# Limiting how many result-row gathers are outstanding on the GpSimd queue in the shared-expert pass

A Trainium2 kernel in raw Bass, reviewed for correctness before it was run.

## The reference

~~~python
import numpy as np
import jax
import jax.numpy as jnp
def _softmax(x, axis=-1):
    return jax.nn.softmax(x, axis=axis)
def _gelu(x):
    return jax.nn.gelu(x, approximate=True)
def _silu(x):
    return jax.nn.silu(x)
def _sigmoid(x):
    return jax.nn.sigmoid(x)
def _layernorm(x, axis=-1, eps=1e-05):
    m = jnp.mean(x, axis=axis, keepdims=True)
    v = jnp.var(x, axis=axis, keepdims=True)
    return (x - m) / jnp.sqrt(v + eps)
def _scatter_add(tgt, idx, src, axis=0):
    return tgt.at[idx].add(src)
def _segment_sum(src, seg, n):
    return jax.ops.segment_sum(src, seg, n)
kernel_name = 'mk_recurrent_d2_jaxref_r8_05c400'
def setup_inputs(seed: int=0):
    np.random.seed(seed)
    _w = jnp.asarray
    def _L0_attn_setup():
        import jax, jax.numpy as jnp
        import numpy as np
        D_MODEL, D_QKV, N_HEADS = (128, 64, 16)
        key = jax.random.key(seed)
        k_x, k_qkv, k_out = jax.random.split(key, 3)
        X = jax.random.normal(k_x, (2, 256, D_MODEL), dtype=jnp.float32)
        W_qkv = jax.random.normal(k_qkv, (D_MODEL, 3 * D_QKV * N_HEADS), dtype=jnp.float32) * D_MODEL ** (-0.5)
        W_out = jax.random.normal(k_out, (D_QKV * N_HEADS, D_MODEL), dtype=jnp.float32) * (D_QKV * N_HEADS) ** (-0.5)
        return {'X': X, 'W_qkv': W_qkv, 'W_out': W_out}
    _L0_attn_in = _L0_attn_setup()
    def _L0_ffn_setup():
        import jax, jax.numpy as jnp
        import numpy as np
        TOP_K = 2
        def _mlp(x, w_fc, w_proj):
            return jnp.square(jax.nn.relu(x @ w_fc.T)) @ w_proj.T
        key = jax.random.key(seed)
        ks = jax.random.split(key, 6)
        B, S, D, E = (4, 256, 128, 8)
        d_ff = 4 * D
        x = jax.random.normal(ks[0], (B, S, D), dtype=jnp.float32)
        router_w = jax.random.normal(ks[1], (E, D), dtype=jnp.float32) * 0.02
        w_fc = jax.random.normal(ks[2], (E, d_ff, D), dtype=jnp.float32) * 0.02
        w_proj = jax.random.normal(ks[3], (E, D, d_ff), dtype=jnp.float32) * 0.02
        shared_fc = jax.random.normal(ks[4], (d_ff, D), dtype=jnp.float32) * 0.02
        shared_proj = jax.random.normal(ks[5], (D, d_ff), dtype=jnp.float32) * 0.02
        return {'x': x, 'router_w': router_w, 'w_fc': w_fc, 'w_proj': w_proj, 'shared_fc': shared_fc, 'shared_proj': shared_proj}
    _L0_ffn_in = _L0_ffn_setup()
    def _L1_attn_setup():
        import jax, jax.numpy as jnp
        import numpy as np
        EPS = 1e-06
        def _rmsnorm(x, w):
            x32 = x.astype(jnp.float32)
            n = x32 * jax.lax.rsqrt(jnp.mean(x32 * x32, axis=-1, keepdims=True) + EPS)
            return n.astype(x.dtype) * w
        def _reference_tuple_inner(u, dt, A, Bmat, C, D, norm_w):
            u = _rmsnorm(u, norm_w)
            Bsz, T, _ = u.shape
            dts = jax.nn.sigmoid(dt)
            a = jnp.exp(-dts * jnp.abs(A))
            t = jnp.arange(T, dtype=jnp.float32)
            h = dts[:, None] * a[:, None] ** t[None, :]
            u_proj = jnp.einsum('bti,is->bst', u, Bmat)
            k = jnp.flip(h, axis=1)[:, None, :]
            x = jax.lax.conv_general_dilated(u_proj, k, window_strides=(1,), padding=[(T - 1, T - 1)], dimension_numbers=('NCW', 'OIW', 'NCW'), feature_group_count=u_proj.shape[1])[:, :, :T]
            x = jnp.transpose(x, (0, 2, 1))
            y = jnp.einsum('bts,so->bto', x, C) + D
            return (y, x[:, -1])
        key = jax.random.key(seed)
        ks = jax.random.split(key, 8)
        I, S, O = (128, 64, 128)
        Bsz, T = (4, 256)
        return {'u': jax.random.normal(ks[0], (Bsz, T, I), dtype=jnp.float32), 'dt': jax.random.normal(ks[1], (S,), dtype=jnp.float32), 'A': jax.random.normal(ks[2], (S,), dtype=jnp.float32), 'Bmat': jax.random.normal(ks[3], (I, S), dtype=jnp.float32) / np.sqrt(S), 'C': jax.random.normal(ks[4], (S, O), dtype=jnp.float32) / np.sqrt(S), 'D': jax.random.normal(ks[5], (O,), dtype=jnp.float32), 'norm_w': jnp.ones((I,), dtype=jnp.float32)}
    _L1_attn_in = _L1_attn_setup()
    def _L1_ffn_setup():
        import jax, jax.numpy as jnp
        import numpy as np
        BLOCK = 16
        _GRID = jnp.array([0.0, 0.5, 1.0, 1.5, 2.0, 3.0, 4.0, 6.0], dtype=jnp.float32)
        _MID = jnp.array([0.25, 0.75, 1.25, 1.75, 2.5, 3.5, 5.0], dtype=jnp.float32)
        def fp4_quant_dequant(x):
            shape = x.shape
            xb = x.reshape(shape[:-1] + (shape[-1] // BLOCK, BLOCK))
            scale = jnp.max(jnp.abs(xb), axis=-1, keepdims=True) / 6.0
            scale = jnp.maximum(scale, jnp.float32(1e-12))
            xn = xb / scale
            idx = jnp.searchsorted(_MID, jnp.abs(xn))
            q = _GRID[idx] * jnp.sign(xn) * scale
            return q.reshape(shape)
        def fp4_linear(x, w):
            xq = fp4_quant_dequant(x)
            wq = fp4_quant_dequant(w)
            return jnp.einsum('bsk,nk->bsn', xq, wq)
        key = jax.random.key(seed)
        k1, k2, k3, k4 = jax.random.split(key, 4)
        H, I = (128, 352)
        x = jax.random.normal(k1, (4, 512, H), dtype=jnp.float32)
        w_gate = jax.random.normal(k2, (I, H), dtype=jnp.float32) * 0.02
        w_up = jax.random.normal(k3, (I, H), dtype=jnp.float32) * 0.02
        w_down = jax.random.normal(k4, (H, I), dtype=jnp.float32) * 0.02
        return {'x': x, 'w_gate': w_gate, 'w_up': w_up, 'w_down': w_down}
    _L1_ffn_in = _L1_ffn_setup()
    _d = {'L0_attn_X': _L0_attn_in['X'], 'L0_attn_W_qkv': _L0_attn_in['W_qkv'], 'L0_attn_W_out': _L0_attn_in['W_out'], 'L0_ffn_router_w': _L0_ffn_in['router_w'], 'L0_ffn_w_fc': _L0_ffn_in['w_fc'], 'L0_ffn_w_proj': _L0_ffn_in['w_proj'], 'L0_ffn_shared_fc': _L0_ffn_in['shared_fc'], 'L0_ffn_shared_proj': _L0_ffn_in['shared_proj'], 'L1_attn_dt': _L1_attn_in['dt'], 'L1_attn_A': _L1_attn_in['A'], 'L1_attn_Bmat': _L1_attn_in['Bmat'], 'L1_attn_C': _L1_attn_in['C'], 'L1_attn_D': _L1_attn_in['D'], 'L1_attn_norm_w': _L1_attn_in['norm_w'], 'L1_ffn_w_gate': _L1_ffn_in['w_gate'], 'L1_ffn_w_up': _L1_ffn_in['w_up'], 'L1_ffn_w_down': _L1_ffn_in['w_down']}
    _x0 = _d['L0_attn_X']
    _d['L0_attn_X'] = jax.random.normal(jax.random.fold_in(jax.random.key(seed), 1), (4, 1024, 128), dtype=_x0.dtype)
    del _x0
    return _d
def reference(L0_attn_X, L0_attn_W_qkv, L0_attn_W_out, L0_ffn_router_w, L0_ffn_w_fc, L0_ffn_w_proj, L0_ffn_shared_fc, L0_ffn_shared_proj, L1_attn_dt, L1_attn_A, L1_attn_Bmat, L1_attn_C, L1_attn_D, L1_attn_norm_w, L1_ffn_w_gate, L1_ffn_w_up, L1_ffn_w_down):
    def _L0_attn_ref(X, W_qkv, W_out):
        import jax, jax.numpy as jnp
        import numpy as np
        D_MODEL, D_QKV, N_HEADS = (128, 64, 16)
        b, s, _ = X.shape
        h, d = (N_HEADS, D_QKV)
        scale = d ** 0.5
        qkv = X @ W_qkv
        qkv = qkv.reshape(b, s, h, d, 3)
        q, k, v = (qkv[..., 0], qkv[..., 1], qkv[..., 2])
        scores = jnp.einsum('bqhd,bkhd->bhqk', q, k) / scale
        weights = jax.nn.softmax(scores, axis=-1)
        attn = jnp.einsum('bhqk,bkhd->bqhd', weights, v)
        return attn.reshape(b, s, h * d) @ W_out
    def _L0_ffn_ref(x, router_w, w_fc, w_proj, shared_fc, shared_proj):
        import jax, jax.numpy as jnp
        import numpy as np
        TOP_K = 2
        def _mlp(x, w_fc, w_proj):
            return jnp.square(jax.nn.relu(x @ w_fc.T)) @ w_proj.T
        B, S, D = x.shape
        E = router_w.shape[0]
        T = B * S
        flat = x.reshape(T, D)
        logits = flat @ router_w.T
        probs = jax.nn.softmax(logits.astype(jnp.float32), axis=-1)
        topk_p, topk_i = jax.lax.top_k(probs, TOP_K)
        topk_w = (topk_p / jnp.maximum(topk_p.sum(-1, keepdims=True), 1e-09)).astype(flat.dtype)
        combine = jnp.zeros((T, E), dtype=flat.dtype)
        combine = combine.at[jnp.arange(T)[:, None], topk_i].add(topk_w)
        out = jnp.zeros_like(flat)
        for e in range(E):
            out = out + _mlp(flat, w_fc[e], w_proj[e]) * combine[:, e:e + 1]
        out = out + _mlp(flat, shared_fc, shared_proj)
        return out.reshape(B, S, D)
    def _L1_attn_ref(u, dt, A, Bmat, C, D, norm_w):
        import jax, jax.numpy as jnp
        import numpy as np
        EPS = 1e-06
        def _rmsnorm(x, w):
            x32 = x.astype(jnp.float32)
            n = x32 * jax.lax.rsqrt(jnp.mean(x32 * x32, axis=-1, keepdims=True) + EPS)
            return n.astype(x.dtype) * w
        def _reference_tuple_inner(u, dt, A, Bmat, C, D, norm_w):
            u = _rmsnorm(u, norm_w)
            Bsz, T, _ = u.shape
            dts = jax.nn.sigmoid(dt)
            a = jnp.exp(-dts * jnp.abs(A))
            t = jnp.arange(T, dtype=jnp.float32)
            h = dts[:, None] * a[:, None] ** t[None, :]
            u_proj = jnp.einsum('bti,is->bst', u, Bmat)
            k = jnp.flip(h, axis=1)[:, None, :]
            x = jax.lax.conv_general_dilated(u_proj, k, window_strides=(1,), padding=[(T - 1, T - 1)], dimension_numbers=('NCW', 'OIW', 'NCW'), feature_group_count=u_proj.shape[1])[:, :, :T]
            x = jnp.transpose(x, (0, 2, 1))
            y = jnp.einsum('bts,so->bto', x, C) + D
            return (y, x[:, -1])
        return _reference_tuple_inner(u, dt, A, Bmat, C, D, norm_w)[0]
    def _L1_ffn_ref(x, w_gate, w_up, w_down):
        import jax, jax.numpy as jnp
        import numpy as np
        BLOCK = 16
        _GRID = jnp.array([0.0, 0.5, 1.0, 1.5, 2.0, 3.0, 4.0, 6.0], dtype=jnp.float32)
        _MID = jnp.array([0.25, 0.75, 1.25, 1.75, 2.5, 3.5, 5.0], dtype=jnp.float32)
        def fp4_quant_dequant(x):
            shape = x.shape
            xb = x.reshape(shape[:-1] + (shape[-1] // BLOCK, BLOCK))
            scale = jnp.max(jnp.abs(xb), axis=-1, keepdims=True) / 6.0
            scale = jnp.maximum(scale, jnp.float32(1e-12))
            xn = xb / scale
            idx = jnp.searchsorted(_MID, jnp.abs(xn))
            q = _GRID[idx] * jnp.sign(xn) * scale
            return q.reshape(shape)
        def fp4_linear(x, w):
            xq = fp4_quant_dequant(x)
            wq = fp4_quant_dequant(w)
            return jnp.einsum('bsk,nk->bsn', xq, wq)
        gate = fp4_linear(x, w_gate)
        y = fp4_linear(x, w_up)
        h = jax.nn.silu(gate) * y
        return fp4_linear(h, w_down)
    x = L0_attn_X
    xn = _layernorm(x, axis=-1)
    s = _L0_attn_ref(xn, L0_attn_W_qkv, L0_attn_W_out)
    g = _silu(_L0_ffn_ref(xn, L0_ffn_router_w, L0_ffn_w_fc, L0_ffn_w_proj, L0_ffn_shared_fc, L0_ffn_shared_proj))
    x = x + s * g
    xn = _layernorm(x, axis=-1)
    s = _L1_attn_ref(xn, L1_attn_dt, L1_attn_A, L1_attn_Bmat, L1_attn_C, L1_attn_D, L1_attn_norm_w)
    g = _silu(_L1_ffn_ref(xn, L1_ffn_w_gate, L1_ffn_w_up, L1_ffn_w_down))
    x = x + s * g
    return x
_drawn_inputs = setup_inputs
def setup_inputs(seed=0):
    import zlib
    import numpy as np
    out = dict(_drawn_inputs(seed))
    spreads = {'L1_attn_norm_w': (1.0, 0.6)}
    factors = {'L0_attn_W_qkv': 8.0,
     'L0_attn_W_out': 8.0,
     'L0_ffn_router_w': 8.0,
     'L0_ffn_w_fc': 8.0,
     'L0_ffn_w_proj': 8.0,
     'L0_ffn_shared_fc': 8.0,
     'L0_ffn_shared_proj': 8.0,
     'L1_attn_dt': 8.0,
     'L1_attn_A': 8.0,
     'L1_attn_Bmat': 7.215,
     'L1_attn_C': 7.166,
     'L1_attn_D': 25.246,
     'L1_ffn_w_gate': 5.873,
     'L1_ffn_w_up': 5.74,
     'L1_ffn_w_down': 5.748}
    for name, (base, spread) in spreads.items():
        noise = np.random.default_rng([zlib.crc32(name.encode()), seed]).standard_normal(out[name].shape)
        drawn = base * np.exp(spread * noise) if base else spread * noise
        out[name] = jnp.asarray(drawn.astype(out[name].dtype))
    for name, factor in factors.items():
        out[name] = (out[name] * factor).astype(out[name].dtype)
    return out
~~~

## The kernel before

This version passed the check below.

Parts that the change does not touch are left out, as marked.

~~~python
import concourse.bass as bass
from concourse import mybir
from contextlib import ExitStack
F32 = mybir.dt.float32
F32R = mybir.dt.float32r
U32 = mybir.dt.uint32
ALU = mybir.AluOpType
ACT = mybir.ActivationFunctionType
AX = mybir.AxisListType
B, T, D = 4, 1024, 128
NT = B * T
P = 128
TILES = NT // P
TPB = T // P
CH = 512
NCH = NT // CH
H, DH = 16, 64
PAIRS = H // 2
NM = 8
K2R = DH + NM
NPR = 8
ADD0 = 8
E, FF = 8, 512
ROUTED = -(-(2 * NT // CH + E - 1) // 4) * 4
FT = FF // P
S = 64
INNER = 352
IB = [(0, 128), (128, 128), (256, 96)]
BLK = 16
LN_EPS = 1e-5
RMS_EPS = 1e-6
# ... lines 32 to 51 left out
def layer0_norm_and_router(nc, ctx, g):
# ... lines 53 to 71 left out
    iota8 = sb("iota8", [P, E], F32)
    before = sb("before", [P, P], F32)
    ones = sb("ln_ones", [P, P], F32)
    carry = sb("carry", [P, E, TILES], F32)
# ... lines 76 to 117 left out
    with nc.Block() as block:
        @block.sync
        def _(sp):
            for b in range(B):
                sp.dma_start(x_tok[:, tiles(b), :], g.inp["X"][b].rearrange("(n p) d -> p n d", p=P)).then_inc(x_in[b], 16)
                if b == 0:
                    for dst, src in ((g.ident, "ident_d"), (rw_raw, "router_wT"), (iota8, "iota8_d"), (before, "before_d"),
                                     (tile_no, "tile_no_d"), (row_no, "row_no_d")):
                        sp.dma_start(dst[:, :], g.inp[src]).then_inc(consts_in, 16)
# ... lines 127 to 203 left out
                v.wait_ge(lg_ready, b + 1)
                nc.vector.tensor_copy(logits[:, r, :].rearrange("p n e -> p (n e)"), ps_lg[b % 2][:, :]).then_inc(lg_done, 1)
                v.wait_ge(lg_done, b + 1)
                for t in range(b * TPB, (b + 1) * TPB):
                    ins = nc.vector.max(top[:, t, :], logits[:, t, :])
                step(ins)
                nc.vector.tensor_tensor(gap[:, r], top[:, r, 1], top[:, r, 0], ALU.subtract).then_inc(gap_done, 1)
                for t in range(b * TPB, (b + 1) * TPB):
                    ins = nc.vector.max_index(top_i[:, t, :], top[:, t, :], logits[:, t, :])
                step(ins)
                step(nc.vector.tensor_copy(top_f[:, r, :], top_i[:, r, 0:2]))
                for k in range(2):
                    ins = nc.vector.tensor_tensor(pick[k][:, r, :], io, top_f[:, r, k:k + 1].to_broadcast(wide), ALU.is_equal)
                step(ins)
                nc.vector.tensor_tensor(picks[:, r, :], pick[0][:, r, :], pick[1][:, r, :], ALU.add).then_inc(picks_done, 1)
            moments(0)
            v.wait_ge(consts_in, 7 * 16)
            nc.vector.tensor_copy(rw_hi[:, :], rw_raw[:, :]).then_inc(rw_done, 1)
            v.wait_ge(rw_done, 1)
            nc.vector.tensor_tensor(rw_lo[:, :], rw_raw[:, :], rw_hi[:, :].bitcast(F32), ALU.subtract).then_inc(rw_done, 1)
            normalise(0)
            moments(1)
            normalise(1)
            moments(2)
            low(0)
            normalise(2)
            moments(3)
            low(1)
            two_largest(0)
            normalise(3)
            low(2)
            two_largest(1)
            low(3)
            two_largest(2)
            two_largest(3)
            v.wait_ge(ratio_done, 1)
            step(nc.vector.tensor_scalar(total[:, :], ratio[:, :], 1.0, None, ALU.add))
            step(nc.vector.reciprocal(g.weight[:, 0, :], total[:, :]))
            step(nc.vector.tensor_tensor(g.weight[:, 1, :], g.weight[:, 0, :], ratio[:, :], ALU.mult))
            v.wait_ge(n_ready, 2)
            step(nc.vector.tensor_copy(in_tile[:, :, :], ps_n[1][:, :].rearrange("p (t e) -> p e t", e=E)))
            step(nc.vector.tensor_tensor_scan(up_to[:, :, :].rearrange("p e t -> p (e t)"), carry[:, :, :].rearrange("p e t -> p (e t)"),
                                              in_tile[:, :, :].rearrange("p e t -> p (e t)"), 0.0, ALU.mult, ALU.add))
            step(nc.vector.tensor_scalar(count[:, :], up_to[:, :, TILES - 1], float(CH - 1), None, ALU.add))
            step(nc.vector.tensor_scalar(count[:, :], count[:, :], CH.bit_length() - 1, None, ALU.logical_shift_right))
            step(nc.vector.tensor_copy(fills[:, :], count[:, :]))
            step(nc.vector.tensor_tensor_scan(ends[:, :], ones[:, 0:E], fills[:, :], 0.0, ALU.mult, ALU.add))
            step(nc.vector.tensor_tensor(starts[:, :], ends[:, :], fills[:, :], ALU.subtract))
            step(nc.vector.scalar_tensor_tensor(base[:, :, :], starts[:, :].unsqueeze(2).to_broadcast([P, E, TILES]), float(CH),
                                                up_to[:, :, :], ALU.mult, ALU.add))
            step(nc.vector.tensor_tensor(base[:, :, :], base[:, :, :], in_tile[:, :, :], ALU.subtract))
            step(nc.vector.tensor_tensor(row[:, :, :], ps_n[0][:, :].rearrange("p (t e) -> p t e", e=E),
                                         base[:, :, :].rearrange("p e t -> p t e"), ALU.add))
            for k in range(2):
                ins = nc.vector.tensor_tensor(mine[k][:, :, :], pick[k][:, :, :], row[:, :, :], ALU.mult)
            step(ins)
            for k in range(2):
                ins = nc.vector.tensor_reduce(pos_f[:, k, :], mine[k][:, :, :], AX.X, ALU.add)
            step(ins)
            step(nc.vector.tensor_copy(g.pos[:, :, :], pos_f[:, :, :]))
            step(nc.vector.tensor_tensor(past[:, :, :], tile_no[:, :].unsqueeze(2).to_broadcast([P, ROUTED, E]),
                                         ends[:, :].unsqueeze(1).to_broadcast([P, ROUTED, E]), ALU.is_ge))
            step(nc.vector.tensor_reduce(owner[:, :], past[:, :, :], AX.X, ALU.add))
            step(nc.vector.tensor_scalar(owner[:, :], owner[:, :], float(E - 1), float(P), ALU.min, ALU.mult))
            step(nc.vector.tensor_scalar(g.tile_w[:, :], owner[:, :], row_no[:, 0:1], None, ALU.add))
        @block.tensor
        def _(pe):
            def transposed(b):
                pe.wait_ge(xn_done, b + 1)
                if b >= 2:
                    pe.wait_ge(lo_done, b - 1)
                for t in range(TPB):
                    ins = nc.tensor.transpose(ps_t[b % 2][:, t * P:(t + 1) * P], x_tok[:, b * TPB + t, :], g.ident[:, :])
                ins.then_inc(xt_ready, 1)
            def router(b):
                pe.wait_ge(lo_done, b + 1)
                if b >= 2:
                    pe.wait_ge(lg_done, b - 1)
                for t in range(TPB):
                    tok = slice(b * T + t * P, b * T + (t + 1) * P)
                    out = ps_lg[b % 2][:, t * E:(t + 1) * E]
                    nc.tensor.matmul(out, g.xh[:, tok], rw_hi[:, :], start=True, stop=False)
                    nc.tensor.matmul(out, g.xh[:, tok], rw_lo[:, :], start=False, stop=False)
                    ins = nc.tensor.matmul(out, g.xl[:, tok], rw_hi[:, :], start=False, stop=True)
                ins.then_inc(lg_ready, 1)
            pe.wait_ge(consts_in, 7 * 16)
            pe.wait_ge(rw_done, 2)
            transposed(0)
            transposed(1)
            router(0)
            transposed(2)
            router(1)
            transposed(3)
            router(2)
            router(3)
            pe.wait_ge(picks_done, B)
            pe.wait_ge(mh_done, 2)
            ones_of = picks[:, :, :].rearrange("p t e -> p (t e)")
            nc.tensor.matmul(ps_n[0][:, :], before[:, :], ones_of, start=True, stop=True).then_inc(n_ready, 1)
            nc.tensor.matmul(ps_n[1][:, :], ones[:, :], ones_of, start=True, stop=True).then_inc(n_ready, 1)
def expert_tiles(nc, ctx, g, routed):
    sb, pb, sem = g.scope(ctx)
    tag = "r_" if routed else "s_"
    NTI = ROUTED if routed else NCH
    NS = 4
    NI = NTI // NS
    NB = NS * FT
    LAST = NI - 1
    LAG = 5
    SPLIT = 2
    NZ = 4
    NH = 8
    NO = 2
    NW = 2 if routed else 1
    NX = 2
    r = sb(tag + "relu", [P, NZ, CH], F32)
    r2 = sb(tag + "relu2", [P, NH, CH], F32)
    h_hi = sb(tag + "h_hi", [P, NH, CH], F32R)
    h_lo = sb(tag + "h_lo", [P, NH, CH], F32R)
    w_raw = [sb(f"{tag}w_raw{s}", [P, 2 * FF], F32) for s in range(NS if routed else 1)]
    w_hi = [sb(f"{tag}w_hi{s}", [P, 2 * FF], F32R) for s in range(NW)]
    w_lo = [sb(f"{tag}w_lo{s}", [P, 2 * FF], F32R) for s in range(NW)]
    if routed:
        w_row = [sb(f"{tag}w_row{s}", [P, 1], U32) for s in range(NS)]
        x_raw = [sb(f"{tag}x_raw{s}", [P, CH // P, D], F32) for s in range(NS)]
        x_hi = [sb(f"{tag}x_hi{s}", [P, CH], F32R) for s in range(NX)]
        x_lo = [sb(f"{tag}x_lo{s}", [P, CH], F32R) for s in range(NX)]
        oT = [sb(f"{tag}oT{s}", [P, CH], F32) for s in range(NO)]
        y_row = [sb(f"{tag}y_row{s}", [P, CH // P, D], F32) for s in range(NS)]
    else:
        oT_all = sb("s_oT", [P, NT], F32)
        y = [sb(f"y{k}", [P, TILES, D], F32) for k in range(2)]
    ps_z = [pb(f"{tag}ps_z{i}", [P, CH]) for i in range(NZ)]
    ps_o = [pb(f"{tag}ps_o{i}", [P, CH]) for i in range(NO)]
    ps_2 = pb(tag + "ps_2", [P, 2 * CH])
    ps_x, ps_y = ps_2[:, 0:CH], ps_2[:, CH:2 * CH]
    w_in = [sem(f"{tag}w_in{s}") for s in range(NS if routed else 1)]
    uphi_done = sem(tag + "uphi_done")
    dnhi_done = sem(tag + "dnhi_done")
    uplo_done = sem(tag + "uplo_done")
    dnlo_done = sem(tag + "dnlo_done")
    z_ready = sem(tag + "z_ready")
    relu_done = sem(tag + "relu_done")
    sq_done = sem(tag + "sq_done")
    hi_done = sem(tag + "hi_done")
    lo_done = sem(tag + "lo_done")
    down_done = sem(tag + "down_done")
    o_done = sem(tag + "o_done")
    y_ready = sem(tag + "y_ready")
    if routed:
        x_in = [sem(f"x_in{s}") for s in range(NS)]
        row_done = sem("row_done")
        xt_ready = sem("xt_ready")
        xhi_done = sem("xhi_done")
        xlo_done = sem("xlo_done")
        y_done = sem("y_done")
        y_out = [sem(f"y_out{s}") for s in range(NS)]
    else:
        y_in = [[sem(f"y_in{b}{k}") for k in range(2)] for b in range(B)]
        sum_step = sem("sum_step")
        sum_done = sem("sum_done")
        gate_done = sem("gate_done")
    def is_int(i, value):
        return isinstance(i, int) and i == value
    def near(i, k, n):
        if k < 0:
            return None if is_int(i, 0) else (i - 1, k + n)
        if k >= n:
            return None if is_int(i, LAST) else (i + 1, k - n)
        return i, k
    def tile(i, s):
        return near(i, s, NS)
    def blk(i, q):
        return near(i, q, NB)
    def turns(eng, body):
        body(0)
        if LAST > 1:
            with eng.Fori(1, LAST) as i:
                body(i)
        body(LAST)
    with nc.Block() as block:
        @block.sync
        def _(sp):
            if not routed:
                sp.dma_start(w_raw[0][:, :], g.inp["shared_d"]).then_inc(w_in[0], 16)
                return
            def load(i, s):
                sp.dma_start(x_raw[s][:, :, :], g.rows[bass.ds((i * NS + s) * CH, CH), :].rearrange("(n p) d -> p n d", p=P)).then_inc(x_in[s], 16)
            for s in range(NS):
                load(0, s)
            with sp.Fori(1, NI) as i:
                for s in range(NS):
                    sp.wait_ge(xt_ready, (i - 1) * NS + s + 1)
                    load(i, s)
        @block.tensor
        def _(pe):
            def tokens(i, s):
                pe.wait_ge(x_in[s], i * 16 + 16)
                if not (is_int(i, 0) and s == 0):
                    pe.wait_ge(xlo_done, i * NS + s)
                for t in range(CH // P):
                    ins = nc.tensor.transpose(ps_x[:, t * P:(t + 1) * P], x_raw[s][:, t, :], g.ident[:, :])
                ins.then_inc(xt_ready, 1)
            def up(i, q):
                s, j = divmod(q, FT)
                if j == 0:
                    if routed:
                        pe.wait_ge(xlo_done, i * NS + s + 1)
                        pe.wait_ge(uplo_done, i * NS + s + 1)
                    elif is_int(i, 0) and s == 0:
                        pe.wait_ge(uplo_done, 1)
                pe.wait_ge(relu_done, i * NB + q + 1)
                w = slice(j * P, (j + 1) * P)
                if routed:
                    xh, xl = x_hi[s % NX][:, :], x_lo[s % NX][:, :]
                else:
                    chunk = bass.ds((i * NS + s) * CH, CH)
                    xh, xl = g.xh[:, chunk], g.xl[:, chunk]
                wh, wl = w_hi[s % NW], w_lo[s % NW]
                z = ps_z[q % NZ][:, :]
                nc.tensor.matmul(z, wh[:, w], xh, start=True, stop=False)
                nc.tensor.matmul(z, wh[:, w], xl, start=False, stop=False)
                nc.tensor.matmul(z, wl[:, w], xh, start=False, stop=True).then_inc(z_ready, 1)
            def down(i, q):
                s, j = divmod(q, FT)
                if j == 0:
                    if routed:
                        pe.wait_ge(dnlo_done, i * NS + s + 1)
                    elif is_int(i, 0) and s == 0:
                        pe.wait_ge(dnlo_done, 1)
                    pe.wait_ge(o_done, i * NS + s + 1)
# ... lines 435 to 440 left out
                nc.tensor.matmul(o, wh[:, w], h_lo[:, q % NH, :], start=False, stop=j == FT - 1).then_inc(down_done, 1)
            def token_rows(i, s):
                pe.wait_ge(o_done, NO + i * NS + s + 1)
                pe.wait_ge(y_done, i * NS + s + 1)
                for t in range(CH // P):
                    ins = nc.tensor.transpose(ps_y[:, t * P:(t + 1) * P], oT[s % NO][:, t * P:(t + 1) * P], g.ident[:, :])
                ins.then_inc(y_ready, 1)
            def body(i):
                for q in range(NB):
                    s, j = divmod(q, FT)
                    up(i, q)
                    if routed and j == 0 and tile(i, s + 1):
                        tokens(*tile(i, s + 1))
                    if blk(i, q - LAG):
                        down(*blk(i, q - LAG))
                    if routed and j == 0 and tile(i, s - 3):
                        token_rows(*tile(i, s - 3))
            pe.sem_inc(down_done, NH)
            pe.sem_inc(y_ready, NO)
            if routed:
                tokens(0, 0)
            turns(pe, body)
            for q in range(NB - LAG, NB):
                down(LAST, q)
            if routed:
                for s in range(NS - 3, NS):
                    token_rows(LAST, s)
                return
            for b in range(B):
                pe.wait_ge(o_done, NO + 2 * b + 2)
                if b:
                    pe.wait_ge(sum_step, b)
                for t in range(TPB):
                    ins = nc.tensor.transpose(ps_2[:, t * P:(t + 1) * P], oT_all[:, b * T + t * P:b * T + (t + 1) * P], g.ident[:, :])
                ins.then_inc(y_ready, 1)
        @block.scalar
        def _(act):
            def weights(i, s, part):
                cols = slice(part * FF, (part + 1) * FF)
                if part == 0:
                    act.wait_ge(w_in[s], i * 16 + 16)
                elif not (is_int(i, 0) and s < NW):
                    act.wait_ge(down_done, NH + (i * NS + s - NW + 1) * FT)
                nc.scalar.activation(w_hi[s % NW][:, cols], w_raw[s][:, cols], ACT.Copy).then_inc((uphi_done, dnhi_done)[part], 1)
            def tokens(i, s):
                act.wait_ge(xt_ready, i * NS + s + 1)
                nc.scalar.activation(x_hi[s % NX][:, :], ps_x, ACT.Copy).then_inc(xhi_done, 1)
            def relu(i, q):
                act.wait_ge(z_ready, i * NB + q + 1)
                act.wait_ge(sq_done, i * NB + q + 1)
                nc.scalar.activation(r[:, q % NZ, :], ps_z[q % NZ][:, :], ACT.Relu).then_inc(relu_done, 1)
            def high(i, q):
                act.wait_ge(sq_done, NZ + i * NB + q + 1)
                act.wait_ge(down_done, i * NB + q + 1)
                nc.scalar.activation(h_hi[:, q % NH, :], r2[:, q % NH, :], ACT.Copy).then_inc(hi_done, 1)
            def result(i, s):
                act.wait_ge(down_done, NH + (i * NS + s + 1) * FT)
                if routed:
                    act.wait_ge(y_ready, i * NS + s + 1)
                    dst = oT[s % NO][:, :]
                else:
                    dst = oT_all[:, bass.ds((i * NS + s) * CH, CH)]
                nc.scalar.activation(dst, ps_o[s % NO][:, :], ACT.Copy).then_inc(o_done, 1)
            def store(i, s):
                act.wait_ge(y_done, i * NS + s + 2)
                act.dma_start(g.results[bass.ds((i * NS + s) * CH, CH), :].rearrange("(n p) d -> p n d", p=P), y_row[s][:, :, :]).then_inc(y_out[s], 16)
            def body(i):
                for q in range(NB):
                    s, j = divmod(q, FT)
                    relu(i, q)
                    if blk(i, q - SPLIT):
                        high(*blk(i, q - SPLIT))
                    if routed and j == 0 and tile(i, s + 1):
                        tokens(*tile(i, s + 1))
                    if routed and j == 1 and tile(i, s + 1):
                        weights(*tile(i, s + 1), 0)
                    if routed and j == 2:
                        if not (is_int(i, 0) and s == 0):
                            weights(i, s, 1)
                        if tile(i, s - 3):
                            store(*tile(i, s - 3))
                    if j == 3 and tile(i, s - 2):
                        result(*tile(i, s - 2))
            act.sem_inc(relu_done, NZ)
            act.sem_inc(o_done, NO)
            if routed:
                tokens(0, 0)
            weights(0, 0, 0)
            weights(0, 0, 1)
            turns(act, body)
            for q in range(NB - SPLIT, NB):
                high(LAST, q)
            for s in range(NS - 2, NS):
                result(LAST, s)
            if routed:
                for s in range(NS - 3, NS):
                    store(LAST, s)
                for s in range(NS):
                    act.wait_ge(y_out[s], 16 * NI)
                return
            for b in range(B):
                act.wait_ge(sum_done, b + 1)
                rows = g.gate[:, b * TPB * D:(b + 1) * TPB * D]
                nc.scalar.activation(rows, rows, ACT.Silu).then_inc(gate_done, 1)
        @block.gpsimd
        def _(pool):
            if not routed:
                for b in range(B):
                    for k in range(2):
                        for t in range(b * TPB, (b + 1) * TPB):
                            nc.gpsimd.indirect_dma_start(y[k][:, t, :], None, g.results[:, :],
                                                         bass.IndirectOffsetOnAxis(ap=g.pos[:, k, t:t + 1], axis=0)).then_inc(y_in[b][k], 16)
                return
            def weight_rows(i, s):
                if not is_int(i, 0):
                    pool.wait_ge(dnlo_done, (i - 1) * NS + s + 1)
                nc.gpsimd.tensor_copy(w_row[s][:, :], g.tile_w[:, bass.ds(i * NS + s, 1)]).then_inc(row_done, 1)
            def weights(s):
                nc.gpsimd.indirect_dma_start(w_raw[s][:, :], None, g.inp["experts_d"],
                                             bass.IndirectOffsetOnAxis(ap=w_row[s][:, 0:1], axis=0)).then_inc(w_in[s], 16)
            def body(i):
                for q in range(NB):
                    s, j = divmod(q, FT)
                    ahead = tile(i, s + NS - 1)
                    if j == 2 and ahead:
                        pool.wait_ge(row_done, ahead[0] * NS + ahead[1] + 1)
                    pool.wait_ge(relu_done, NZ + i * NB + q + 1)
                    pool.wait_ge(lo_done, i * NB + q + 1)
                    nc.gpsimd.tensor_tensor(r2[:, q % NH, :], r[:, q % NZ, :], r[:, q % NZ, :], ALU.mult).then_inc(sq_done, 1)
                    if j == 1 and ahead:
                        weight_rows(*ahead)
                    if j == 2 and ahead:
                        weights(ahead[1])
            pool.sem_inc(sq_done, NZ)
            for s in range(NS - 1):
                weight_rows(0, s)
            pool.wait_ge(row_done, NS - 1)
            for s in range(NS - 1):
                weights(s)
            turns(pool, body)
        @block.vector
        def _(v):
            def rest(i, s, part):
                cols = slice(part * FF, (part + 1) * FF)
                v.wait_ge((uphi_done, dnhi_done)[part], i * NS + s + 1)
                nc.vector.tensor_tensor(w_lo[s % NW][:, cols], w_raw[s][:, cols], w_hi[s % NW][:, cols].bitcast(F32),
                                        ALU.subtract).then_inc((uplo_done, dnlo_done)[part], 1)
            def tokens(i, s):
                v.wait_ge(xhi_done, i * NS + s + 1)
                nc.vector.tensor_tensor(x_lo[s % NX][:, :], ps_x, x_hi[s % NX][:, :].bitcast(F32), ALU.subtract).then_inc(xlo_done, 1)
            def square(i, q):
                v.wait_ge(relu_done, NZ + i * NB + q + 1)
                v.wait_ge(lo_done, i * NB + q + 1)
                nc.vector.tensor_tensor(r2[:, q % NH, :], r[:, q % NZ, :], r[:, q % NZ, :], ALU.mult).then_inc(sq_done, 1)
            def low(i, q):
                v.wait_ge(hi_done, i * NB + q + 1)
                nc.vector.tensor_tensor(h_lo[:, q % NH, :], r2[:, q % NH, :], h_hi[:, q % NH, :].bitcast(F32), ALU.subtract).then_inc(lo_done, 1)
            def token_rows(i, s):
                v.wait_ge(y_ready, NO + i * NS + s + 1)
                if not is_int(i, 0):
                    v.wait_ge(y_out[s], i * 16)
                nc.vector.tensor_copy(y_row[s][:, :, :].rearrange("p t d -> p (t d)"), ps_y).then_inc(y_done, 1)
            def body(i):
                for q in range(NB):
                    s, j = divmod(q, FT)
                    if not routed:
                        square(i, q)
                    if blk(i, q - SPLIT):
                        low(*blk(i, q - SPLIT))
                    if not routed:
                        continue
                    if j == 0 and tile(i, s + 1):
                        tokens(*tile(i, s + 1))
                    if j == 1 and tile(i, s + 1):
                        rest(*tile(i, s + 1), 0)
                    if j == 1 and tile(i, s - 3):
                        token_rows(*tile(i, s - 3))
                    if j == 2 and not (is_int(i, 0) and s == 0):
                        rest(i, s, 1)
            v.sem_inc(lo_done, NH)
            if routed:
                v.sem_inc(y_done, 1)
                tokens(0, 0)
            else:
                v.sem_inc(sq_done, NZ)
            rest(0, 0, 0)
            rest(0, 0, 1)
            turns(v, body)
            for q in range(NB - SPLIT, NB):
                low(LAST, q)
            if routed:
                for s in range(NS - 3, NS):
                    token_rows(LAST, s)
                return
            gate = g.gate[:, :].rearrange("p (t d) -> p t d", d=D)
            for b in range(B):
                v.wait_ge(y_ready, NO + b + 1)
                for k in range(2):
                    v.wait_ge(y_in[b][k], TPB * 16)
                    for t in range(b * TPB, (b + 1) * TPB):
                        other = ps_2[:, t % TPB * P:(t % TPB + 1) * P] if k == 0 else gate[:, t, :]
                        ins = nc.vector.scalar_tensor_tensor(gate[:, t, :], y[k][:, t, :], g.weight[:, k, t:t + 1], other, ALU.mult, ALU.add)
                    ins.then_inc((sum_step, sum_done)[k], 1)
                    if k == 0:
                        v.wait_ge(sum_step, b + 1)
def layer0_attention(nc, ctx, g):
    sb, pb, sem = g.scope(ctx)
    N = B * PAIRS
    KT = T // P
    STEPS = 2 * KT
    CK = 2 * STEPS
    SCALE = DH ** -0.5
    HALVES = 16
    PER_STEP = HALVES // KT
    EARLY = 2
    COPIED = 4 * 16
    PARTS = 4
    ADDS = 2 * (KT - 1)
    qkv, wout, w_hi, w_lo, wo = g.qkv, g.wout, g.w_hi, g.w_lo, g.wo
    K2, probs, psum_k, mask, ones = g.K2, g.probs, g.psum_k, g.mask, g.ones
    w_in, preset, w_staged, wlo_staged, add_done = g.attn_w_in, g.preset, g.w_staged, g.wlo_staged, g.add_done
# ... lines 662 to 665 left out
    V = [sb(f"V{p}", [P, KT, 2 * DH], F32) for p in range(2)]
# ... lines 667 to 693 left out
    LIST = [("K0", 0, "v"), ("K1", 1, "v"), ("den1", 2, "v"), ("Q0", 3, "v"), ("max1", 6, "v"), ("out1", 7, "v"),
            ("Q1", 8, "v"), ("V0", 9, "a"), ("den0", 10, "v"), ("V1", 11, "a"), ("VT0", 13, "a"), ("max0", 14, "v"),
            ("out0", 14, "v"), ("VT1", 15, "a")]
    FIRST = ["K0", "Q0", "K1", "Q1", "V0", "V1", "VT0", "max0", "VT1"]
    FIRST_HALVES = {"K1": range(0, 2), "Q1": range(2, 6), "V0": range(6, 10), "V1": range(10, 13), "VT0": range(13, HALVES)}
    DVE_AT = {1: ["K0"], 2: ["K1"], 3: ["rec1 0", "rec1 1"], 4: ["Q0"], 5: ["rec1 2", "rec1 3"], 6: ["attn1"],
              7: ["max1"], 8: ["out1"], 9: ["Q1"], 11: ["rec0 0", "rec0 1"], 12: ["rec0 2", "rec0 3"], 13: ["attn0"],
              15: ["max0", "out0"]}
    LAST = ["den1", "out1"]
    PLACE = {name: i for i, (name, _, _) in enumerate(LIST)}
    STEP = {t: [name for name, step, _ in LIST if step == t] for t in range(STEPS)}
    READER = {name: r for name, _, r in LIST}
    PER = {c: sum(r == c for r in READER.values()) for c in "av"}
    AHEAD = {c: sum(READER[n] == c for n in FIRST) for c in "av"}
    READ = {"a": xa_done, "v": xv_done}
# ... lines 709 to 736 left out
    with nc.Block() as block:
# ... lines 738 to 756 left out
        def _(pe):
            def other(n, par, name, b):
                o = bank(n, name)
                if n is None:
                    i = FIRST.index(name)
                    if i >= 2:
                        pe.wait_ge(READ[READER[FIRST[i - 2]]], reads(n, FIRST[i - 2]))
                elif n is N:
                    pe.wait_ge(xa_done, N * PER["a"] + AHEAD["a"])
                    pe.wait_ge(xv_done, N * PER["v"] + AHEAD["v"])
                elif PLACE[name] >= 2:
                    before = LIST[PLACE[name] - 2][0]
                    pe.wait_ge(READ[READER[before]], reads(n, before))
                elif name == "K0":
                    pe.wait_ge(xv_done, n * PER["v"] + AHEAD["v"])
                else:
                    pe.wait_ge(xa_done, n * PER["a"] + AHEAD["a"])
                if name[0] in "KQ" or name in ("V0", "V1"):
                    c = "QKV".index(name[0])
                    tok = bass.ds(b * T + int(name[1]) * CH, CH)
# ... lines 777 to 781 left out
                    ins = nc.tensor.matmul(o[:, :], w_lo[:, c, :], g.xh[:, tok], start=False, stop=True)
                elif name in ("VT0", "VT1"):
                    pe.wait_ge(xa_done, reads(n, "V" + name[2]))
                    for t in range(CH // P):
                        col = int(name[2]) * CH + t * P
                        ins = nc.tensor.transpose(o[:, t * P:(t + 1) * P], vT[:, col:col + P], g.ident[:, :])
                elif name in ("max0", "max1"):
                    unit = 0 if n is None else n * 2 + (1 if name == "max1" else 2)
                    pe.wait_ge(mx_done, unit + 1)
                    ins = nc.tensor.matmul(o[DH:K2R, 0:P], mx[:, :], g.ident[:, :], start=True, stop=True)
                elif name in ("den0", "den1"):
                    hf = int(name[3])
                    pe.wait_ge(add_done, ADD0 + n * 2 * ADDS + (0 if hf else ADDS))
# ... lines 795 to 864 left out
        def _(act):
# ... lines 866 to 870 left out
            def read(n, name, par):
# ... lines 872 to 875 left out
                if name[0] in "KQ":
# ... lines 877 to 880 left out
                    ins.then_inc(hi_done, 1)
                elif name in ("V0", "V1"):
                    cols = slice(int(name[1]) * CH, (int(name[1]) + 1) * CH)
                    nc.scalar.activation(vT[:, cols], o[:, :], ACT.Copy).then_inc(xa_done, 1)
                elif name in ("VT0", "VT1"):
                    half = int(name[2])
                    tiles = V[par][:, 4 * half:4 * half + 4, :].rearrange("p t d -> p (t d)")
# ... lines 888 to 946 left out
        def _(v):
# ... lines 948 to 967 left out
            def read(n, name, par):
# ... lines 969 to 971 left out
                if name[0] in "KQ":
# ... lines 973 to 978 left out
                    ins.then_inc(xv_done, 1)
                elif name[:3] == "max":
                    hf = int(name[3])
                    v.wait_ge(x_ready, nth(n, name))
# ... lines 983 to 1003 left out
            for n, par in pairs(v):
                for t in range(STEPS):
                    for what in DVE_AT.get(t, []):
                        if what[:3] == "rec":
                            inverse(n, int(what[3]), int(what[5]))
                        elif what[:4] == "attn":
                            normalise(n, int(what[4]))
                        else:
# ... lines 1012 to 1019 left out
QS = 7
MAGIC = 1.5 * 2.0 ** 22
def quantise(nc, v, q_step, base, streams):
    n = len(streams)
    for k in range(QS):
        for i, (x, s, rs, val, m) in enumerate(streams):
# ... lines 1026 to 1029 left out
            if k == 0:
                ins = nc.vector.tensor_reduce(s, x, AX.X, ALU.max, apply_absolute_value=True)
            elif k == 1:
                ins = nc.vector.tensor_scalar(s, s, 1.0 / 6.0, 1e-12, ALU.mult, ALU.max)
            elif k == 2:
                ins = nc.vector.reciprocal(rs, s)
            elif k == 3:
                ins = nc.vector.scalar_tensor_tensor(val, x, 1.0 - 2.0 ** -23, rs.unsqueeze(2).to_broadcast(wide), ALU.mult, ALU.mult)
            elif k == 4:
                ins = nc.vector.tensor_scalar(m.bitcast(U32), val.bitcast(U32), 0x7F800000, None, ALU.bitwise_and)
            elif k == 5:
                ins = nc.vector.tensor_scalar(m, m, 1.0, MAGIC, ALU.max, ALU.mult)
            else:
                ins = nc.vector.tensor_tensor(val, val, m, ALU.add)
            ins.then_inc(q_step, 1)
def layer1(nc, ctx, g):
    sb, pb, sem = g.scope(ctx)
    TC = CH // P
    NBX = TC * D // BLK
    NBI = INNER // BLK
    HT = TC // 2
    HALF = T // CH
    LAST = NCH - 1
# ... lines 1053 to 1177 left out
    A_END, B_END, X_END = QS, 3 * QS - 1, 3 * QS
    with nc.Block() as block:
# ... lines 1180 to 1259 left out
        def _(act):
# ... lines 1261 to 1287 left out
            def gate_up(c):
                for t in range(TC):
                    act.wait_ge(gu_ready, c * TC + t + 1)
                    if not first(c) or t >= 2:
                        act.wait_ge(h_done, c * TC + t - 1)
                    nc.scalar.activation(sg[:, t % 2, :], ps_gate[t % 2], ACT.Silu)
# ... lines 1294 to 1347 left out
        def _(v):
# ... lines 1349 to 1437 left out
            def gated(c):
                if first(c):
                    v.wait_ge(y_done, NCH // 2)
                elif isinstance(c, int):
                    v.wait_ge(y_done, NCH)
                v.wait_ge(g1_done, c + 1)
# ... lines 1444 to 1450 left out
        def _(pe):
# ... lines 1452 to 1489 left out
            def gate_up(c):
                pe.wait_ge(xqT_done, c + 1)
                for t in range(TC):
                    if not first(c) or t >= 2:
                        pe.wait_ge(sg_done, c * TC + t - 1)
                    tok = slice(t * P, (t + 1) * P)
# ... lines 1496 to 1527 left out
            def body(c):
# ... lines 1529 to 1532 left out
                if first(c):
                    pe.wait_ge(ud_done, B)
                    recurrence(0)
                    pe.wait_ge(y_done, NCH // 2)
                elif no_result(c):
                    pe.wait_ge(y_done, NCH)
                else:
# ... lines 1540 to 1558 left out
class Shared:
    def __init__(self, nc):
        self.nc = nc
    def scope(self, ctx):
        nc = self.nc
        def sb(name, shape, dt):
            return ctx.enter_context(nc.sbuf_tensor(name, shape, dt))
        def pb(name, shape):
            return ctx.enter_context(nc.psum_tensor(name, shape, F32))
        def sem(name):
            return ctx.enter_context(nc.semaphore(name))
        return sb, pb, sem
def program(nc, args, out):
# ... lines 1572 to 1574 left out
    g.rows = nc.dram_tensor("rows", (ROUTED * CH, D), F32, kind="Internal").ap()
    g.results = nc.dram_tensor("results", (ROUTED * CH, D), F32, kind="Internal").ap()
# ... lines 1577 to 1601 left out
def layouts(np, a):
# ... lines 1603 to 1615 left out
    return {
# ... lines 1617 to 1629 left out
        "dt_d": c(np.tile(a["L1_attn_dt"], 2).reshape(P, 1)),
        "A_d": c(np.tile(a["L1_attn_A"], 2).reshape(P, 1)),
# ... lines 1632 to 1639 left out
def kernel(**inputs):
# ... lines 1641 to 1645 left out
    for name, value in layouts(np, {k: np.asarray(v) for k, v in inputs.items()}).items():
        arrays[f"in_{name}"] = value
        args[name] = nc.dram_tensor(f"in_{name}", value.shape, mybir.dt.from_np(value.dtype), kind="ExternalInput").ap()
    out = nc.dram_tensor("out_x", (B, T, D), F32, kind="ExternalOutput").ap()
# ... lines 1650 to 1653 left out
~~~

## The change

In the shared-expert pass, GpSimd issues 64 indirect DMAs that bring the routed results back into token order, eight for each batch and each of the two chosen experts. The change keeps at most `IN_FLIGHT = 2` of them outstanding, so descriptors for the whole set do not pile up on the queue. Before each gather, GpSimd waits until the gather two places earlier has completed. It uses the existing `y_in[b][k]` semaphores and carries the count across the boundary from one group to the next.

~~~diff
--- before.py
+++ after.py
@@ -310,8 +310,9 @@
     NB = NS * FT
     LAST = NI - 1
     LAG = 5
     SPLIT = 2
+    IN_FLIGHT = 2
     NZ = 4
     NH = 8
     NO = 2
     NW = 2 if routed else 1
@@ -547,8 +548,13 @@
             if not routed:
                 for b in range(B):
                     for k in range(2):
                         for t in range(b * TPB, (b + 1) * TPB):
+                            if t % TPB >= IN_FLIGHT:
+                                pool.wait_ge(y_in[b][k], (t % TPB - IN_FLIGHT + 1) * 16)
+                            elif b or k:
+                                before = (b, 0) if k else (b - 1, 1)
+                                pool.wait_ge(y_in[before[0]][before[1]], (TPB + t % TPB - IN_FLIGHT + 1) * 16)
                             nc.gpsimd.indirect_dma_start(y[k][:, t, :], None, g.results[:, :],
                                                          bass.IndirectOffsetOnAxis(ap=g.pos[:, k, t:t + 1], axis=0)).then_inc(y_in[b][k], 16)
                 return
             def weight_rows(i, s):
~~~

## The check

The check is the build for the chip, then a run in the instruction-level simulator with its race detector on. The run must end, and the outputs must be finite and agree with the reference within bounds. The ways it can end:

A. it passes
B. a data race: two accesses to the same memory (SBUF, PSUM or DRAM) that nothing orders, a PSUM bank conflict among them
C. a semaphore race: a wait that different increments can meet, or an increment or clear that is not ordered with a wait and can change what the wait sees
D. deadlock or hang: instructions wait on each other for ever, whether the build finds the cycle, the simulator stops, or the run times out
E. NaN or inf turns up in an output or on the way
F. wrong values: finite, but they differ from the reference by more than the check allows
G. a read of memory that was never written or still holds another tile's data, or an access out of bounds
H. the build refuses the kernel: no space, an operand or instruction that the hardware rules do not allow, or a check of the builder such as low-precision accumulation
I. the chip stops the program with an error

## The review, before the run

**What changed.** Only the `if not routed:` branch of the GpSimd block differs. The routed pass never reaches the new lines, so its counts are as before.

**Indices and deadlock.**
- Every group issues `TPB` = 8 gathers of +16, so each `y_in[b][k]` ends at 128.
- Inside a group, t = 2..7 waits for 16, 32, 48, 64, 80, 96. The gathers already issued allow 32..112, so each target is reachable.
- At a boundary, t = 0 waits for (8+0-2+1)·16 = 112 on the previous group and t = 1 waits for 128. That group has already issued 128.
- `before` is `(b, 0)` when k = 1 and `(b - 1, 1)` when k = 0. This matches the issue order. For b = k = 0 and t < 2 there is no wait.
- GpSimd waits only on DMAs it has issued itself, and those wait on nothing later. No cycle appears.

**Data.**
- Each gather writes its own slice `y[k][:, t, :]`, and no slice is reused.
- The reader is Vector, behind `v.wait_ge(y_in[b][k], TPB * 16)`. This is the full count of the group, so all eight gathers have landed.
- `g.results` and `g.pos` are produced in earlier blocks, and their ordering is unchanged. The routed pass still drains `y_out[s]` to `16 * NI` before it ends.
- Shapes, dtypes, PSUM banks and numerics are untouched. The values gathered are the same.

**Semaphore meaning: the place that deserves the least trust.** The line is `pool.wait_ge(y_in[b][k], (t % TPB - IN_FLIGHT + 1) * 16)`.
- Take b = k = 0, t = 2. Gathers 0 and 1 have both been issued with no wait between them, and both do `.then_inc(y_in[0][0], 16)`. The wait asks for 16 and is meant to say that gather 0 is done.
- Nothing orders the two completions. The Trainium skill's DMA page says the increment of a DMA issued from GpSimd is sixteen separate +1 writes from engines that finish independently. It also says that two DMAs in flight on one semaphore can satisfy the earlier one's threshold together.
- The value 16 can therefore be all of gather 0, all of gather 1, or eight increments from each. Sharing the GpSimd queue does not help, since the same page says that placement on one queue does not order completions.
- The ambiguity repeats at later trips. At t = 3 the target is 32 with up to 48 issued. At each boundary t = 0 asks for 112 with 128 issued.
- Only the t = 1 boundary wait (128 of 128) is unambiguous.

No data depends on these partial waits, since they only throttle. Wrong values are thus unlikely. A race detector that judges waits by which increments can meet them would still object.

**Comparison with the rest of the kernel.** In the visible code, DMA semaphores are either waited on for their whole total or have one transfer outstanding.
- `consts_in` is awaited at `7 * 16`, and the old use of `y_in` was awaited only at `TPB * 16`.
- `x_in[s]`, `w_in[s]` and `y_out[s]` are split per slot, and each slot is reloaded only after its consumer has signalled.
- The passing version therefore gives no evidence, in the lines shown, that an intermediate wait with two transfers in flight is accepted.
- With `IN_FLIGHT = 1` every target would equal the whole issued count and be sound. With two, and each wait meant for the older one alone, each parity needs its own semaphore.

The main way to pass is that the detector treats gathers from one GpSimd queue as completing in order.

Chances: A 0.18, B 0.03, C 0.74, D 0.02, E 0.005, F 0.01, G 0.005, H 0.01, I 0.00.

Forecast: C

## The result

The version failed with a semaphore race.

~~~text
SemaphoreRace: Pool (I-5808) waits for semaphore $186 y_in00 >= 16, which can be met by Pool (I-5802) (incremented it to 16) and also by Pool (I-5805) (incremented it to 32): on hardware the wait may pass after either.
~~~

## The repair

A later version passed the same check. Against the failing version:

~~~diff
--- before.py
+++ after.py
@@ -305,19 +305,19 @@
     sb, pb, sem = g.scope(ctx)
     tag = "r_" if routed else "s_"
     NTI = ROUTED if routed else NCH
     NS = 4
     NI = NTI // NS
     NB = NS * FT
     LAST = NI - 1
     LAG = 5
     SPLIT = 2
-    IN_FLIGHT = 2
+    LANES = 4
     NZ = 4
     NH = 8
     NO = 2
     NW = 2 if routed else 1
     NX = 2
     r = sb(tag + "relu", [P, NZ, CH], F32)
     r2 = sb(tag + "relu2", [P, NH, CH], F32)
     h_hi = sb(tag + "h_hi", [P, NH, CH], F32R)
     h_lo = sb(tag + "h_lo", [P, NH, CH], F32R)
@@ -354,19 +354,19 @@
     if routed:
         x_in = [sem(f"x_in{s}") for s in range(NS)]
         row_done = sem("row_done")
         xt_ready = sem("xt_ready")
         xhi_done = sem("xhi_done")
         xlo_done = sem("xlo_done")
         y_done = sem("y_done")
         y_out = [sem(f"y_out{s}") for s in range(NS)]
     else:
-        y_in = [[sem(f"y_in{b}{k}") for k in range(2)] for b in range(B)]
+        y_in = [sem(f"y_in{i}") for i in range(LANES)]
         sum_step = sem("sum_step")
         sum_done = sem("sum_done")
         gate_done = sem("gate_done")
     def is_int(i, value):
         return isinstance(i, int) and i == value
     def near(i, k, n):
         if k < 0:
             return None if is_int(i, 0) else (i - 1, k + n)
         if k >= n:
@@ -540,28 +540,27 @@
                     act.wait_ge(y_out[s], 16 * NI)
                 return
             for b in range(B):
                 act.wait_ge(sum_done, b + 1)
                 rows = g.gate[:, b * TPB * D:(b + 1) * TPB * D]
                 nc.scalar.activation(rows, rows, ACT.Silu).then_inc(gate_done, 1)
         @block.gpsimd
         def _(pool):
             if not routed:
+                n = 0
                 for b in range(B):
                     for k in range(2):
                         for t in range(b * TPB, (b + 1) * TPB):
-                            if t % TPB >= IN_FLIGHT:
-                                pool.wait_ge(y_in[b][k], (t % TPB - IN_FLIGHT + 1) * 16)
-                            elif b or k:
-                                before = (b, 0) if k else (b - 1, 1)
-                                pool.wait_ge(y_in[before[0]][before[1]], (TPB + t % TPB - IN_FLIGHT + 1) * 16)
+                            if n >= LANES:
+                                pool.wait_ge(y_in[n % LANES], n // LANES * 16)
                             nc.gpsimd.indirect_dma_start(y[k][:, t, :], None, g.results[:, :],
-                                                         bass.IndirectOffsetOnAxis(ap=g.pos[:, k, t:t + 1], axis=0)).then_inc(y_in[b][k], 16)
+                                                         bass.IndirectOffsetOnAxis(ap=g.pos[:, k, t:t + 1], axis=0)).then_inc(y_in[n % LANES], 16)
+                            n += 1
                 return
             def weight_rows(i, s):
                 if not is_int(i, 0):
                     pool.wait_ge(dnlo_done, (i - 1) * NS + s + 1)
                 nc.gpsimd.tensor_copy(w_row[s][:, :], g.tile_w[:, bass.ds(i * NS + s, 1)]).then_inc(row_done, 1)
             def weights(s):
                 nc.gpsimd.indirect_dma_start(w_raw[s][:, :], None, g.inp["experts_d"],
                                              bass.IndirectOffsetOnAxis(ap=w_row[s][:, 0:1], axis=0)).then_inc(w_in[s], 16)
             def body(i):
@@ -636,19 +635,20 @@
                 low(LAST, q)
             if routed:
                 for s in range(NS - 3, NS):
                     token_rows(LAST, s)
                 return
             gate = g.gate[:, :].rearrange("p (t d) -> p t d", d=D)
             for b in range(B):
                 v.wait_ge(y_ready, NO + b + 1)
                 for k in range(2):
-                    v.wait_ge(y_in[b][k], TPB * 16)
+                    for lane in range(LANES):
+                        v.wait_ge(y_in[lane], (2 * b + k + 1) * TPB // LANES * 16)
                     for t in range(b * TPB, (b + 1) * TPB):
                         other = ps_2[:, t % TPB * P:(t % TPB + 1) * P] if k == 0 else gate[:, t, :]
                         ins = nc.vector.scalar_tensor_tensor(gate[:, t, :], y[k][:, t, :], g.weight[:, k, t:t + 1], other, ALU.mult, ALU.add)
                     ins.then_inc((sum_step, sum_done)[k], 1)
                     if k == 0:
                         v.wait_ge(sum_step, b + 1)
 def layer0_attention(nc, ctx, g):
     sb, pb, sem = g.scope(ctx)
     N = B * PAIRS
~~~

## Which parts matter

Each of these was run through the same check:

- only the part of the repair at lines 549 to 549 (from `for b in range(B):`) of the failing version: failed with a semaphore race, as before

## Why

**The fault.** The increments and the waits use one semaphore per group, with two gathers outstanding on it:

- each gather ends in `.then_inc(y_in[b][k], 16)`;
- the throttle is `pool.wait_ge(y_in[b][k], (t % TPB - IN_FLIGHT + 1) * 16)`.

**How the message arises.** A wait of 16 on `y_in00` occurs once, at b = 0, k = 0, t = 2, where (2 - 2 + 1)·16 = 16.

1. At t = 0 and t = 1 neither branch adds a wait, because `elif b or k` is false. Both gathers are issued freely.
2. In issue order they bring the count to 16 and then 32. These are the message's I-5802 and I-5805.
3. At t = 2 Pool waits for 16. Nothing orders the two completions, so either gather can meet the wait. The tool reports exactly this.

**How widely it repeats.** There are 62 throttle waits.

- In each of the eight groups, t = 2..7 asks for 16 less than has been issued, with two gathers possibly in flight. That is 48 waits.
- At the seven group boundaries, t = 0 asks for 112 of 128 issued, which is 7 more.
- Only the seven boundary waits at t = 1, 128 of 128, name a single state.

The tool names only the first ambiguous wait. That the other 54 would be refused is a deduction.

**What removes it.** Gathers are numbered by `n` and dealt to four semaphores by `y_in[n % LANES]`. Three changes act together.

- The declaration `y_in = [sem(f"y_in{i}") for i in range(LANES)]` and the increment on `y_in[n % LANES]` give each lane its own count.
- Before gather `n`, the wait is `pool.wait_ge(y_in[n % LANES], n // LANES * 16)`. That lane has had exactly `n // LANES` gathers issued, so the target is everything issued on it. At most one gather per lane is in flight, and one increment alone can meet the wait.
- Vector must follow the new keys. It waits on every lane for `(2 * b + k + 1) * TPB // LANES * 16`, which is 32 per completed group. The lane's third gather is not issued until Pool has seen 32. So Vector's first target cannot be met by a later increment, and the same holds for later groups.

This cures the ambiguity: each throttle wait now means that the gather four places earlier has landed.

**What the partial run decides.** The part at line 549 of the failing version, run alone, failed as before. That place in the diff is where `n = 0` is added, and it leaves the waits and increments as they were. The remaining parts were not run separately. They depend on one another, since a flat `y_in` no longer fits `y_in[b][k]`.

**What is not settled.** The depth also rose from 2 to 4. By the same arithmetic two lanes would do (not run), as would `IN_FLIGHT = 1` with the old semaphores, where every target equals the issued count (not run). Removing the throttle returns to the version before, which passed. No run shows what the limit gains.

## On a chip

The wait is ambiguous on hardware too: the Trainium skill's page "DMA: Bandwidth & Descriptors" says a DMA issued from GpSimd gets its 16 as a +1 from each of 16 engines that finish independently, and that two DMAs in flight on one semaphore can fill the earlier one's count. Here the harm would be a throttle that lets go too early, not wrong data, because by the code each gather writes its own slice and Vector still waits for the whole `TPB * 16`. No run here shows whether extra outstanding gathers hurt the queue.

## The review in hindsight

The review was right, and it named the very wait the tool named: b = k = 0, t = 2, target 16, two gathers issued with no wait between them. The deciding step was to set the target of each throttle wait against the amount already issued on that semaphore, and not to stop at reachability. Reachability alone (16 of 32, 32 of 48, 112 of 128) clears deadlock and makes the code look sound.

It also kept two questions apart. Data safety rests on Vector's wait for 128 and was intact, while the meaning of the partial wait was not. It compared the new waits with the others in the kernel and saw that the passing earlier version gave no evidence, in the lines shown, for a partial wait with two transfers in flight.

Its suggestion that each parity needs its own semaphore is the same idea as the repair, which uses four lanes. No real flaw stands out.

## What to carry to other kernels

When a throttle is added to a stream of DMAs, compare every wait's target with the total issued so far on that semaphore. Give each in-flight slot its own semaphore, so that each throttle wait asks for everything issued on it so far, and re-derive the consumer's targets for the new keys. Here the race detector refused a partial wait although it protected no data.
